# A change to a kernel

A Trainium2 kernel in raw Bass. Each change is traced through the code before it is run; then its result is given, and at the end why.

## The inputs

The reference program's inputs, by name, type and shape:

~~~text
x: float32 [32, 128, 128]
ctx_1024: float32 [32, 77, 128]
g_xattn: float32 [1]
g_ffn: float32 [1]
L0_xattn_w_q: float32 [128, 128]
L0_xattn_w_k: float32 [128, 128]
L0_xattn_w_v: float32 [128, 128]
L0_xattn_w_o: float32 [128, 128]
L0_ffn_sW1: float32 [1, 128, 512]
L0_ffn_sb1: float32 [1, 512]
L0_ffn_sW2: float32 [1, 512, 128]
L0_ffn_sb2: float32 [1, 128]
L0_ffn_rW1: float32 [15, 128, 256]
L0_ffn_rb1: float32 [15, 256]
L0_ffn_rW2: float32 [15, 256, 128]
L0_ffn_rb2: float32 [15, 128]
L0_ffn_gW: float32 [128, 15]
L0_ffn_gb: float32 [15]
~~~

## The kernel

This version passes the check below. Parts that the changes do not touch are left out, as marked.

~~~python
import math
from contextlib import ExitStack
import concourse.bass as bass
from concourse import mybir
P = 128
F32 = mybir.dt.float32
F32R = mybir.dt.float32r
I32 = mybir.dt.int32
U32 = mybir.dt.uint32
ALU = mybir.AluOpType
ACT = mybir.ActivationFunctionType
AX = mybir.AxisListType
EPS = 1e-5
def flamingo_kernel(nc, x, ctxT, g_xattn, g_ffn, wqT, wkT, wvT, woT, w1_chunks, b1_cols, sW2, w2_experts, b2, sb2,
                    gW, gb, ident, picks, consts, out):
    B, S, D = x.shape
    KP = ctxT.shape[1] // B
# ... lines 18 to 25 left out
    GB = 4
    NG = B // GB
    GT = GB * S
    GK = GB * KP
    EP = gW.shape[1]
    E = EP - 1
    NCH = w1_chunks.shape[1]
    CR, CS = 2, 4
    K = 3
    SCALE = float(DK) ** -0.5
    HALF = NG // 2
    BT = HALF * GT
    BLK = 256
    BC = BLK // P
    NX = NY = 4
    NF = BT * K // BLK
    NT = E + 1
    NB = NF + NT // 2
    NU = 2 * NB
# ... lines 45 to 47 left out
    assert NF == (NX - 1) * NW and NB % NX == 0
    AREA = 4096
    SPARE = (E - 1) * AREA + BT + 2 * BLK
    HALF_ROWS = (E + 1) * AREA
# ... lines 52 to 57 left out
    PAD_ROWS = 4
    AMONG = 2
    PADS = P // (BT // BLK * PAD_ROWS)
    TABLE = 3
    MOVES = 3
    EXT = E + 1
    ROW = D + EXT
# ... lines 65 to 68 left out
    xd = [nc.dram_tensor(f"rows_by_expert{h}", [HALF_ROWS, (ROW, D)[h]], F32) for h in range(2)]
    qd = nc.dram_tensor("q_split", [2, P, 2, GT], F32)
    kd = nc.dram_tensor("k_split", [2, P, 2, GK], F32)
    yd = nc.dram_tensor("outs_by_block", [NB * BLK, D], F32)
    zd = nc.dram_tensor("outs_by_token", [HALF * BACK_ROWS, D], F32)
    def paired(u):
        return u % NX == PAIRED
    def rounds(r, n):
        return n * (2 * 16 if r == PAIRED else 16)
    def top_slot(r):
        return r % 2 if r < HALF else 2 + r - HALF
    def wholes(u):
        return u + 1 - (u + 1) // NX
    with ExitStack() as ctx:
        def sb(name, shape, dt=F32):
            return ctx.enter_context(nc.sbuf_tensor(name, shape, dt))
        def sem(name):
            return ctx.enter_context(nc.semaphore(name))
        def xn2(n):
            return xn2_half[n * P // BT][:, n % (BT // P), :]
        x_all = sb("x_all", [P, B, D])
        xn2_flat = sb("xn2_flat", [P, BT // P * ROW + BT // P * D])
        xn2_sent = xn2_flat[:, 0:BT // P * ROW].rearrange("p (b d) -> p b d", d=ROW)
        xn2_half = [xn2_sent[:, :, 0:D], xn2_flat[:, BT // P * ROW:].rearrange("p (b d) -> p b d", d=D)]
        w2_all = sb("w2_all", [P, E * CR * P])
        xn = w2_all[:, 0:GT].rearrange("p (b d) -> p b d", b=GB)
        xnT = w2_all[:, GT:2 * GT]
        k_parts = w2_all[:, 2 * GT:2 * GT + 2 * GK].bitcast(F32R).rearrange("p (m k) -> p m k", m=2)
        ctx_buf = w2_all[:, 2 * GT + 2 * GK:2 * GT + 4 * GK].rearrange("p (u k) -> p u k", u=2)
        w_qT, w_kT, w_vT = (w2_all[:, 2 * GT + 4 * GK + i * P:2 * GT + 4 * GK + (i + 1) * P] for i in range(3))
# ... lines 99 to 104 stand in the diff
        sb2_bc = sb("sb2_bc", [P, D])
        gw_sb = sb("gw_sb", [P, EP])
        gb_bc = sb("gb_bc", [P, E])
        con = sb("con", [P, consts.shape[1]])
        after = con[:, 0:P]
        expert_rows = con[0:EP, P:2 * P]
        at = 2 * P
        expert_iota = con[:, at:at + E]
        expert_base = con[:, at + E:at + 2 * E]
        at += 2 * E
        before_rows, through_rows, own_rows, before_units = (con[:, at + i * E:at + (i + 1) * E] for i in range(4))
        at += 4 * E
        floors = con[:, at:at + 2]
        pair_vals, unit_vals, expert_vals, odd_unit = ([con[:, at + 2 + i:at + 3 + i] for i in n] for n in (range(3), range(3, 5), range(5, 10), range(10, 11)))
        at += 13
        slot_iota = con[:, at:at + SLOTS]
        unit_iota = con[:, at + SLOTS:at + SLOTS + NT]
        spare_words = con[0:1, at + SLOTS + NT:at + SLOTS + NT + 3]
        pad_steps = con[:, at + SLOTS + NT + 3:at + SLOTS + NT + 3 + PADS]
        at += SLOTS + NT + 3 + PADS
        token_places = con[:, at:at + BT // P]
        after_r = sb("after_r", [P, P], F32R)
        ones_r = sb("ones_r", [P, P], F32R)
        ident_sb = sb("ident_sb", [P, P])
        ident_r = sb("ident_r", [P, P], F32R)
        half_pow = sb("half_pow", [P, GB])
        gelu_probe = sb("gelu_probe", [P, 2])
        gates = sb("gates", [P, 2])
        tanh_g = sb("tanh_g", [P, 2])
        zeros = sb("zeros", [P, PAD_ROWS * ROW])
# ... lines 135 to 141 left out
        k_heads = sb("k_heads", [P, 2, HG, HQ, GB, KP], F32R)
        w1_ring = sb("w1_ring", [P, PAIRED, 2, CR, P], F32R)
        pair_w1 = sb("pair_w1", [P, 2, CR, P])
        max_cols = sb("max_cols", [P, 2, H], F32R)
        v_pad = sb("v_pad", [P, 2, GB * H // 2 * VP])
        probs = sb("probs", [P, 2, H * S])
        oT = sb("oT", [P, 2, 2 * S])
        r_den = sb("r_den", [P, H // 2, 2])
        on = sb("on", [P, 2, D])
        onT = sb("onT", [P, 2, S])
        x2T = sb("x2T", [P, GT])
        scored = sb("scored", [P, GB, E + 8])
        logits = scored[:, :, 0:E]
        top = scored[:, :, E:E + 8]
        top_at = sb("top_at", [P, 2 + HALF, GB, 8], U32)
        late_shifted = sb("late_shifted", [P, 2 * GB, E + K])
        shifted, expd = (late_shifted[:, i * GB:(i + 1) * GB] for i in range(2))
        total, inverse = (sb(n, [P, 2 * GB]) for n in ("total", "inverse"))
        picked = sb("picked", [P, GB, K, E])
        chosen = sb("chosen", [P, 2, GB + 1, EP], F32R)
        seen = sb("seen", [P, 2, EP], F32R)
        placed = sb("placed", [P, GB, K, E])
        row_of = sb("row_of", [P, NG, GB * K], I32)
        gate_of = sb("gate_of", [P, B, K])
        counts = sb("counts", [EP, 2])
        filled = sb("filled", [P, 3])
        slot_of = sb("slot_of", [P, 3])
        block_at = sb("block_at", [P, SLOTS])
        unit_at = sb("unit_at", [P, NT])
        block_words = sb("block_words", [1, 2 * NW, 3], I32)
        pad_at = sb("pad_at", [P, 2 * PADS], I32)
        moved = sb("moved", [P, MOVES, E])
        place_of = oT[:].rearrange("p u t -> p (u t)")[:, 2 * 2 * S - NB * BC:2 * 2 * S].bitcast(I32).rearrange("p (u c) -> p u c", c=BC)
        where, past = (m.rearrange("p (t k e) -> p t k e", k=K, e=E) for m in (x2T[:, 0:GB * HALF // 2 * K * E],
                                                                              oT[:].rearrange("p u t -> p (u t)")[:, 0:GB * HALF // 2 * K * E]))
        move = placed[:].rearrange("p b k e -> p (b k e)")[:, 0:GB * HALF // 2 * K].rearrange("p (t k) -> p t k", k=K)
        back_row = sb("back_row", [P, HALF, GB * K], I32)
        k_flat = k_heads[:].rearrange("p u g h b k -> p (u g h b k)")
        s_hi, s_lo = ([k_flat[:, 2 * m * GT + r * GT:2 * m * GT + (r + 1) * GT] for r in range(2)] for m in range(2))
        picks_raw = xn2_flat[KS:KT, 0:HQ * GK]
        picks_r = w1_ring[KS:KT].rearrange("p r m c f -> p (r m c f)")[:, 0:HQ * GK]
        w1_now = [w1_ring[:, r] for r in range(PAIRED)]
        q_flat = q_parts[:].rearrange("p m t -> p (m t)")
        xs_hi, xs_lo = ([q_flat[:, (2 * m + r) * BLK:(2 * m + r + 1) * BLK] for r in range(2)] for m in range(2))
        x_rows = [[raw_flat[:, r * BC * ROW:r * BC * ROW + BC * d].rearrange("p (c d) -> p c d", c=BC) for r in range(NX)] for d in (ROW, D)]
        p_flat = probs[:].rearrange("p r t -> p (r t)")
        b2_all = p_flat[:, 0:E * D]
        y_flat = p_flat[:, H * S:2 * H * S]
        y_rows = [y_flat[:, r * BLK:(r + 1) * BLK].rearrange("p (c d) -> p c d", c=BC) for r in range(NY)]
        hid = [y_flat[:, (NY + r * CR) * BLK:(NY + (r + 1) * CR) * BLK].rearrange("p (c t) -> p c t", c=CR) for r in range(2)]
        hid_s = [p_flat[:, r * CS * GT:(r + 1) * CS * GT].rearrange("p (c t) -> p c t", c=CS) for r in range(2)]
        v_flat = v_pad[:].rearrange("p u c -> p (u c)")
        GBACK = GB * K * D
        back_k = k_flat[:, 4 * GT:4 * GT + 5 * GBACK].bitcast(F32)
        back_q = q_stack[:].bitcast(F32).rearrange("p u g t -> p (u g t)")
        back = [b.rearrange("p (m d) -> p m d", m=GB * K) for b in [back_k[:, r * GBACK:(r + 1) * GBACK] for r in range(HALF)]
                + [v_flat[:, r * GBACK:(r + 1) * GBACK] for r in range(2)] + [back_q[:, r * GBACK:(r + 1) * GBACK] for r in range(2)]]
        HELD_K = 5 * GBACK // BLK
        held = [h.rearrange("p (c d) -> p c d", c=BC) for h in [back_k[:, u * BLK:(u + 1) * BLK] for u in range(HELD_K)]
                + [back_q[:, 2 * GBACK + u * BLK:2 * GBACK + (u + 1) * BLK] for u in range(NB - HELD_K)]]
        mixed = v_flat[:, 2 * GBACK:2 * GBACK + GT].rearrange("p (b d) -> p b d", b=GB)
        xs_whole = v_flat[:, 2 * GBACK + GT:2 * GBACK + GT + BLK]
        psum = ctx.enter_context(nc.psum_tensor("psum", [P, 8, 512], F32))
        s_ps = [psum[:, 0, :], psum[:, 1, :]]
        st_ps = [psum[:, 2, :], psum[:, 3, :]]
        m_ps = psum[0:HQ, 4, :]
        a_ps = psum[:, 6, :]
        t_ps = psum[:, 7, 0:2 * S]
        onT_ps = psum[:, 7, 2 * S:3 * S]
        y_ps = psum[:, 7, 3 * S:4 * S]
# ... lines 212 to 229 left out
        pads_in = [sem(f"pads{h}_in") for h in range(2)]
# ... lines 231 to 276 left out
        t2_done = sem("t2_done")
# ... lines 278 to 301 left out
        w1_ready = sem("w1_ready")
# ... lines 303 to 347 left out
        def _(sp):
# ... lines 349 to 372 left out
                    for b in range(2):
                        sp.wait_ge(q0_in[b], 3 * 16)
                elif g >= 3:
                    sp.wait_ge(q_in[g % 2], q_loaded(g - 2))
                sp.dma_start(qd[g % 2], q_parts[:].bitcast(F32)).then_inc(q_sent, 16)
            def zero_q(g, done):
                sp.dma_start(q_stack[KS:KT, g % 2].bitcast(F32).rearrange("p g (b s) -> p (g b) s", b=GB), zero_rows[KS:KT, :].bitcast(F32).unsqueeze(1).broadcast_to([HQ, HG * GB, S])
                             ).then_inc(done, 16)
            def first_q(b, r):
                m = r % 2
                sp.dma_start(q_stack[r * GR:(r + 1) * GR, 0, :, b * 2 * S:(b + 1) * 2 * S].bitcast(F32),
                             qd[0].rearrange("(g p) m t -> m p g t", g=HG)[m, :, :, b * 2 * S:(b + 1) * 2 * S]).then_inc(q0_in[b], 16)
            def load_q(g):
                if g >= 2:
                    sp.wait_ge(st_done, (g - 1) * GB * HG)
                if g >= 2:
                    zero_q(g, q_in[g % 2])
                sp.wait_ge(q_sent, g * 16)
                for r, m in enumerate((0, 1, 0)):
                    sp.dma_start(q_stack[r * GR:(r + 1) * GR, g % 2].bitcast(F32), qd[g % 2].rearrange("(g p) m t -> m p g t", g=HG)[m]
                                 ).then_inc(q_in[g % 2], 16)
            def load_w1(p):
                ends = min(p * 4 + 4, NCH)
                if p >= 2:
                    sp.wait_ge(w1_ready, p - 1)
                sp.dma_start(w_raw[:, p % 2, 0:ends - p * 4, :], w1_chunks[:, p * 4:ends, :]).then_inc(w_raw_in[p % 2], 16)
            words, unit_pairs, experts = {}, {}, {}
            def load_rows(u):
                half, v = divmod(u, NB)
# ... lines 402 to 408 stand in the diff
                if v % NX == 0:
                    _, (words[u // NX], pairs, experts[u // NX]) = nc.values_load_multi_w_load_instructions(
                        block_words[0:1, u // NX, :], engines=[mybir.EngineType.SP], min_val=0, max_val=(1 << 24) - 1, skip_runtime_bounds_check_because=WORD_BOUND)
                    unit_pairs[u // NX] = nc.s_assert_within(pairs, 0, (1 << 18) - 1, skip_runtime_bounds_check_because=PAIR_BOUND)
                if u >= NX:
                    sp.wait_ge(turned, u - NX + 1)
                    sp.wait_ge(targeted, min(u - NX + 1, NB))
                if not paired(u):
                    word = words[u // NX]
                    code = word % 256 if v % NX == 0 else word // (1 << 8) % 256 if v % NX == 1 else word // (1 << 16)
                    sp.dma_start(x_rows[half][u % NX], xd[half][bass.ds(code * BLK, BLK), :].rearrange("(p c) d -> p c d", c=BC)).then_inc(rows_in[u % NX], 16)
                    return
                for code, i in ((unit_pairs[u // NX] % 512, 0), (unit_pairs[u // NX] // 512, 1)):
                    sp.dma_start(x_rows[half][PAIRED][:, i, :], xd[half][bass.ds(code * P, P), :]).then_inc(rows_in[PAIRED], 16)
            def load_pair_w1(q):
                if q >= 1:
                    sp.wait_ge(l1_done, q * NX * CR)
                for i in range(2):
                    e = nc.s_assert_within(experts[q] // (1 << 4 * (PAIRED + i)) % 16, 0, E - 1, skip_runtime_bounds_check_because=EXPERT_BOUND)
                    sp.dma_start(pair_w1[:, i], w1_chunks[:, bass.ds(e * CR + CS, CR), :]).then_inc(pair_w1_in, 16)
            def load_w2(i):
                if i == 0:
                    sp.wait_ge(xT_done, NG)
                    sp.wait_ge(q_done, NG)
                    sp.wait_ge(v_done, NG)
                    sp.wait_ge(k_sent, NG * 16)
                part = slice(i * E * CR * P // 3, (i + 1) * E * CR * P // 3)
                sp.dma_start(w2_all[:, part], w2_experts[:, part]).then_inc(w2_in, 16)
            load_x(0)
# ... lines 438 to 458 left out
            sp.wait_ge(q_lo_ready, 1)
            sp.dma_start(qd[0][:, 1, 0:2 * S], q_parts[:, 1, 0:2 * S].bitcast(F32)).then_inc(q0_lo_sent, 16)
            sp.wait_ge(q0_hi_sent, 16)
            first_q(0, 0)
            sp.wait_ge(q0_lo_sent, 16)
            first_q(0, 1)
            send_k(1)
            sp.wait_ge(q0_rest_sent, 16)
            for r in range(3):
                first_q(1, r)
            sp.wait_ge(k_zeroed, 2)
            load_picks(1)
            load_k(1, 0, 3 * HQ)
            send_q(1)
            load_ctx(2)
            load_q(1)
            load_x(3)
            for p in range(2):
                load_w1(p)
            for dst, src in ((gb_bc[:], gb.rearrange("(a e) -> a e", a=1).partition_broadcast(P)),
                             (sb2_bc[:], sb2.partition_broadcast(P)), (gw_sb[:], gW), (con[:], consts), (b1c[:], b1_cols),
                             (w2_shared[:], sW2.rearrange("(c p) d -> p c d", p=P))):
                sp.dma_start(dst, src).then_inc(moe_in, 16)
            for t in range(B):
                g, o = divmod(t, GB)
                if t >= 1:
                    sp.wait_ge(s_done, t * HG)
                if (t - 2) % 3 == 0 and 2 <= (t - 2) // 3 + 1 < PIECES:
# ... lines 487 to 494 stand in the diff
                    load_q(g + 1)
                if o == 1 and g + 4 < NG:
                    load_x(g + 4)
                if o == 1 and g + 3 < NG:
                    load_ctx(g + 3)
                if o == 2 and g + 2 < NG:
                    send_q(g + 2)
                if o == 3 and g + 2 < NG:
                    send_k(g + 2)
                if 25 <= t < 28:
                    load_w2(t - 25)
            for u in range(NX):
                load_rows(u)
            load_pair_w1(0)
            sp.wait_ge(av_done, B - 1)
            sp.dma_start(b2_all, b2.partition_broadcast(P)).then_inc(b2_in, 16)
            def store_rows(u):
                half, v = divmod(u, NB)
                sp.wait_ge(y_ready, u + 1)
                if half == 0:
                    if u == 0:
                        sp.wait_ge(st_done, B * HG)
                    sp.dma_start(held[u], y_rows[u % NY]).then_inc(rows_out[u % NY], 16)
                    return
                at = (NF + v // NX if paired(u) else v - v // NX) * BLK
                dst = yd[at:at + BLK, :].rearrange("(c p) d -> p c d" if paired(u) else "(p c) d -> p c d", c=BC)
                sp.dma_start(dst, y_rows[u % NY]).then_inc(rows_out[u % NY], 16)
            for u in range(NX, NU):
# ... lines 523 to 532 stand in the diff
            sp.wait_ge(results_out, NB * BC * 16)
            for j in range(HALF):
                sp.dma_start(back[j], zd[j * BACK_ROWS:(j + 1) * BACK_ROWS, :].rearrange("(p m) d -> p m d", p=P)).then_inc(back_in[j], 16)
            for j in range(NG - 1):
                sp.wait_ge(combined, (j + 1) * K)
                sp.dma_start(out[j * GB:(j + 1) * GB, :, :].rearrange("b t d -> t b d"), x_all[:, j * GB:(j + 1) * GB, :]).then_inc(out_done, 16)
            for b in range(GB):
                sp.wait_ge(combined, (NG - 1) * K + (b + 1) * K)
                sp.dma_start(out[B - GB + b, :, :], x_all[:, B - GB + b, :]).then_inc(out_done, 16)
            sp.wait_ge(out_done, (NG - 1 + GB) * 16)
        @block.gpsimd
        def _(pool):
            pool.memset(half_pow[:], -0.5)
            pool.memset(zeros[:], 0.0).then_inc(zeroed, 1)
            pool.memset(chosen[:].bitcast(F32), 0.0)
            pool.memset(ones_r[:].bitcast(F32), 1.0).then_inc(zeroed, 1)
            pool.wait_ge(zeroed, 2)
            nc.gpsimd.tensor_copy(zero_rows[:], zeros[:, 0:P]).then_inc(zeroed, 1)
            def pow1(g):
                pool.wait_ge(ln1_step, 2 * g + 2)
                if g >= 1:
                    pool.wait_ge(xn_ready, g * GB)
                nc.gpsimd.tensor_scalar(var1[:], mv1[:, :, 1:2].rearrange("p b a -> p (b a)"), EPS, None, ALU.add).then_inc(var1_ready, 1)
                pool.wait_ge(var1_ready, g + 1)
                nc.gpsimd.tensor_tensor(rstd1[:], var1[:], half_pow[:], ALU.pow).then_inc(ln1_rstd, 1)
            def pow2(r):
                pool.wait_ge(ln2_step, r + 1)
                if r >= 1:
                    pool.wait_ge(xn2_ready, r * GB)
                nc.gpsimd.tensor_scalar(var2[:], mv2[:, :, 1:2].rearrange("p b a -> p (b a)"), EPS, None, ALU.add).then_inc(var2_ready, 1)
                pool.wait_ge(var2_ready, r + 1)
                nc.gpsimd.tensor_tensor(rstd2[:], var2[:], half_pow[:], ALU.pow).then_inc(ln2_rstd, 1)
            def scatter(r, first, end):
                half = r // HALF
                if first == 0:
                    pool.wait_ge(rows_placed, r + 1)
                    if half == 0:
                        pool.wait_ge(marked, r + 1)
                        pool.wait_ge(marks_sent, 2)
                for m in range(first, end):
                    n = r * GB + m // K
                    nc.gpsimd.indirect_dma_start(xd[half][:, :], bass.IndirectOffsetOnAxis(ap=row_of[:, r, m:m + 1], axis=0),
# ... lines 575 to 583 stand in the diff
            pool.memset(q_stack[KS:P, 0].bitcast(F32), 0.0).then_inc(q_zeroed, 1)
            pool.wait_ge(q_zeroed, 1)
            pool.wait_ge(k_zeroed, 1)
            pool.wait_ge(k_half_zeroed, 1)
            pool.wait_ge(k_sent, 16)
            for hh in range(HQ):
                pool.dma_start(k_heads[2 * GR + hh * DK:2 * GR + (hh + 1) * DK, 0, :, hh].bitcast(F32).rearrange("p g b k -> p g (b k)"),
                               kd[0].rearrange("(g h p) m c -> m h p g c", g=HG, h=HQ)[1, hh]).then_inc(k0_rest_in, 16)
            pow1(1)
            pool.wait_ge(q_lo_ready, 1)
            pool.dma_start(qd[0][:, :, 2 * S:4 * S], q_parts[:, :, 2 * S:4 * S].bitcast(F32)).then_inc(q0_rest_sent, 16)
            pool.wait_ge(ln1_rstd, 2)
            pool.memset(probs[P // 2:P, 0], 0.0).then_inc(probs_zeroed[0], 1)
            pool.wait_ge(probs_zeroed[0], 1)
            pool.memset(k_heads[:, 1].bitcast(F32), 0.0).then_inc(k_zeroed, 1)
            pool.wait_ge(k_zeroed, 2)
            pool.memset(q_stack[KS:P, 1].bitcast(F32), 0.0).then_inc(q_zeroed, 1)
            pool.wait_ge(q_zeroed, 2)
            pool.memset(probs[P // 2:P, 1], 0.0).then_inc(probs_zeroed[1], 1)
            pool.wait_ge(probs_zeroed[1], 1)
            for t in range(B):
                g, o = divmod(t, GB)
                r = g - 2
                if t == 0:
                    pow1(2)
                if o == 3 and g + 3 < NG:
                    pow1(g + 3)
                if o == 2 and g >= 1:
                    pow2(g - 1)
                if t in (TABLE_AT + 2, TABLE_AT + 3):
                    for i in range(PADS // 2):
                        pad_rows(0, (t - TABLE_AT - 2) * (PADS // 2) + i)
                s = r if o == 3 else r - 1
                if s >= 0:
# ... lines 618 to 620 left out
                    if t < B - 1:
                        pool.wait_ge(exp_done, t * HG + 2)
                        pool.wait_ge(max_done, (t + 1) * HG + 3)
                        scatter(s, m + 1, m + 2)
                        pool.wait_ge(exp_done, t * HG + 4)
                        scatter(s, m + 2, m + 3)
            def send_result(n):
                u, c = divmod(n, BC)
                if c == 0:
                    pool.wait_ge(rows_out[u % NY], 16 * (u // NY + 1))
                    pool.wait_ge(targeted, u + 1)
                nc.gpsimd.indirect_dma_start(zd[:, :], bass.IndirectOffsetOnAxis(ap=place_of[:, u, c:c + 1], axis=0), held[u][:, c, :], None,
                                             bounds_check=HALF * BACK_ROWS - 1, oob_is_err=False).then_inc(results_out, 16)
            def gather(n):
                i, m = divmod(n, GB * K)
                j = HALF + i
                if n == 0:
                    pool.wait_ge(st_done, B * HG)
                    pool.wait_ge(av_done, B)
                    pool.wait_ge(back_step, BACK)
                    for q in range(NY):
                        pool.wait_ge(rows_out[q], 16 * NW * 2)
                if j < NG - 1:
                    k, b = divmod(m, GB)
                else:
                    b, k = divmod(m, K)
                nc.gpsimd.indirect_dma_start(back[j][:, k * GB + b, :], None, yd[:, :],
                                             bass.IndirectOffsetOnAxis(ap=back_row[:, i, b * K + k:b * K + k + 1], axis=0)).then_inc(back_in[j] if j < NG - 1 else last_in[b], 16)
            later = [(NG - 3, m) for m in range(1, GB * K)] + [(r, m) for r in (NG - 2, NG - 1) for m in range(GB * K)]
            for n, (r, m) in enumerate(later):
                if r == NG - 1 and m == 0:
# ... lines 652 to 661 stand in the diff
                gather(n)
        @block.scalar
        def _(act):
            def lead_k(g):
                act.wait_ge(k_done, g + 1)
                if g >= 1:
                    act.wait_ge(k_sent, g * 16)
                nc.scalar.activation(k_parts[:, 0, :], front_bank(g, 0)[:, 0:GK], ACT.Copy).then_inc(k_hi_ready, 1)
            def xT_leaves(g):
                act.wait_ge(xT_done, g + 1)
                nc.scalar.activation(xnT[:], front_bank(g, 1), ACT.Copy).then_inc(xT_out, 1)
            def lead_q(g):
                act.wait_ge(q_done, g + 1)
                if g == 1:
                    act.wait_ge(q0_hi_sent, 16)
                    act.wait_ge(q0_lo_sent, 16)
                    act.wait_ge(q0_rest_sent, 16)
                elif g >= 2:
                    act.wait_ge(q_sent, (g - 1) * 16)
                nc.scalar.activation(q_parts[:, 0, :], front_bank(g, 2), ACT.Copy).then_inc(q_hi_ready, 1)
            def apply1(g, first, end):
                act.wait_ge(shift1_ready, g + 1)
                if g >= 1:
                    act.wait_ge(xT_done, g)
                for b in range(first, end):
                    ins = nc.scalar.activation(xn[:, b, :], x_all[:, g * GB + b, :], ACT.Identity, bias=shift1[:, b:b + 1], scale=rstd1[:, b:b + 1])
                ins.then_inc(xn_ready, end - first)
            def apply2(r, first, end):
                act.wait_ge(shift2_ready, r + 1)
# ... lines 691 to 702 left out
            def max_rows(n):
                act.wait_ge(mT_done, n + 1)
                b, u = n % GB, n // GB % 2
                nc.scalar.activation(q_stack[KS:KT, u, :, b * S:(b + 1) * S], m_ps.rearrange("h (g s) -> h g s", g=HG), ACT.Copy).then_inc(m_ready, 1)
# ... lines 707 to 713 left out
            def oT_leaves(n):
# ... lines 715 to 717 left out
                nc.scalar.activation(oT[:, n % 2, :], a_ps[:, 0:2 * S], ACT.Copy).then_inc(oT_ready, 1)
            def onT_leaves(n):
                act.wait_ge(t2_done, n + 1)
# ... lines 721 to 723 left out
            def lead_w1(p):
                chunks = slice(p * 4, min(p * 4 + 4, NCH))
                act.wait_ge(w_raw_in[p % 2], (p // 2 + 1) * 16)
                nc.scalar.activation(w1[:, 0, chunks, :], w_raw[:, p % 2, 0:chunks.stop - p * 4, :], ACT.Copy).then_inc(w1_lead, 1)
# ... lines 728 to 740 left out
            act.dma_start(qd[0][:, 0, 0:2 * S], q_parts[:, 0, 0:2 * S].bitcast(F32)).then_inc(q0_hi_sent, 16)
            apply1(1, 0, GB)
            act.wait_ge(q0_hi_sent, 16)
            act.dma_start(q_stack[2 * GR:3 * GR, 0, :, 0:2 * S].bitcast(F32), qd[0].rearrange("(g p) m t -> m p g t", g=HG)[0, :, :, 0:2 * S]
# ... lines 745 to 751 left out
            for t in range(B):
# ... lines 753 to 783 left out
            def lead_rows(u):
# ... lines 785 to 787 left out
                nc.scalar.activation(xs_hi[u % 2], psum[:, u % 2, 0:BLK], ACT.Copy).then_inc(xs_hi_ready, 1)
# ... lines 789 to 796 left out
            def gelu(u):
                half, v = divmod(u, NB)
                of = [expert(u, i) for i in range(2 if paired(u) else 1)]
                size = BLK // len(of)
# ... lines 801 to 812 left out
            onT_leaves(B - 2)
            oT_leaves(B - 1)
            act.wait_ge(tanh_done, 1)
            nc.scalar.activation(gelu_probe[:], tanh_g[:], ACT.Gelu)
            for u in range(NU):
                gelu(u)
                if u == 0:
                    onT_leaves(B - 1)
# ... lines 821 to 854 left out
        def _(dve):
# ... lines 856 to 884 left out
            def trail_w1(p):
                chunks = slice(p * 4, min(p * 4 + 4, NCH))
                dve.wait_ge(w1_lead, p + 1)
                nc.vector.tensor_tensor(w1[:, 1, chunks, :], w_raw[:, p % 2, 0:chunks.stop - p * 4, :], w1[:, 0, chunks, :].bitcast(F32),
                                        ALU.subtract).then_inc(w1_ready, 1)
# ... lines 890 to 898 left out
            def normalise(n):
                dve.wait_ge(r_ready, n + 1)
                if n >= 2:
                    dve.wait_ge(t2_done, n - 1)
                nc.vector.tensor_tensor(on[:, n % 2, :].rearrange("q (s h d) -> q s h d", h=2, d=DK),
# ... lines 904 to 941 left out
            def mark(r):
# ... lines 943 to 947 left out
                with nc.allow_low_precision(reason="zeros and ones"):
                    nc.vector.tensor_reduce(chosen[:, r % 2, 0:GB, 0:E], picked[:].rearrange("p b k e -> p b e k"), AX.X, ALU.add).then_inc(route_step, 1)
            def place(r):
# ... lines 951 to 953 left out
                if r < HALF:
                    dve.wait_ge(picks_round, 1)
                    nc.vector.scalar_tensor_tensor(xn2_sent[:, r * GB:(r + 1) * GB, D:D + E], picked[:, :, 2, :], 2.0, picked[:, :, 1, :],
# ... lines 957 to 983 left out
            def table(h, step):
# ... lines 985 to 988 left out
                elif step == 1:
                    dve.wait_ge(expanded, h + 1)
                    nc.vector.tensor_tensor(pad_at[:, h * PADS:(h + 1) * PADS], ps[:, 2:3].broadcast_to([P, PADS]), pad_steps, ALU.add).then_inc(pads_ready, 1)
# ... lines 992 to 994 left out
                elif step == 2:
                    dve.wait_ge(slotted, h + 1)
                    nc.vector.tensor_copy(slot_of[:], ps[:, 4:7]).then_inc(slot_out, 1)
                    if h == 1:
                        to_whole, past_whole, first_past = (moved[:, i, :] for i in range(MOVES))
                        nc.vector.tensor_tensor(to_whole, ps[:, 64:64 + E], expert_base, ALU.subtract).then_inc(moves_ready, 1)
                        nc.vector.tensor_scalar(past_whole, ps[:, 80:80 + E], float(NF * BLK + (NT - 1) * P), None, ALU.add).then_inc(moves_ready, 1)
# ... lines 1002 to 1012 left out
            def trail_rows(u):
                if paired(u):
                    dve.wait_ge(turned, u + 1)
                    dve.wait_ge(l1_done, (u - 1) * CR)
                    nc.vector.tensor_copy(xs_whole, psum[:, u % 2, 0:BLK]).then_inc(xs_lo_ready, 1)
                    return
                dve.wait_ge(xs_hi_ready, wholes(u))
                nc.vector.tensor_tensor(xs_lo[u % 2], psum[:, u % 2, 0:BLK], xs_hi[u % 2].bitcast(F32), ALU.subtract).then_inc(xs_lo_ready, 1)
# ... lines 1021 to 1023 left out
            def target(u):
                of = [expert(u, i) for i in range(2 if paired(u) else 1)]
                size = BC // len(of)
                got = x_rows[0][u % NX]
                for i, e in enumerate(of):
                    some = slice(i * size, (i + 1) * size)
                    ins = nc.vector.scalar_tensor_tensor(place_of[:, u, some].unsqueeze(2), got[:, some, bass.ds(e + D, 1)], float(GB),
                                                         got[:, some, ROW - 1:ROW], ALU.mult, ALU.add)
                ins.then_inc(targeted, 1)
            def stage(u):
                q = u // NX
                if u % NB == 0:
                    dve.wait_ge(table_ready, TABLE * (u // NB + 1))
# ... lines 1037 to 1043 left out
                nc.vector.tensor_copy(w1_now[u % NX], w1[:, :, bass.ds(expert(u) * CR + CS, CR), :]).then_inc(staged, 1)
            def rows_result(u):
# ... lines 1046 to 1051 left out
                size = BC // len(of)
                got = psum[:, 4 + u % 2 * 2, 0:BLK].rearrange("p (c d) -> p c d", c=BC)
                for i, e in enumerate(of):
                    ins = nc.vector.tensor_tensor(y_rows[u % NY][:, i * size:(i + 1) * size, :], got[:, i * size:(i + 1) * size, :],
                                                  b2_all[:, bass.ds(e * D, D)].unsqueeze(1).broadcast_to([P, size, P]), ALU.add)
# ... lines 1057 to 1083 left out
            for t in range(B):
                g, o = divmod(t, GB)
                ahead = g + 2 < NG
                if t + 1 < B:
# ... lines 1088 to 1105 left out
                if t + 1 < B:
# ... lines 1107 to 1130 left out
                if t >= B - NX + 1:
                    stage(t - (B - NX + 1))
# ... lines 1133 to 1136 left out
                if t == 3:
# ... lines 1138 to 1142 left out
                    nc.vector.tensor_copy(xn2_sent[:, :, ROW - 1:ROW], token_places.unsqueeze(2)).then_inc(marks_sent, 1)
                    nc.vector.memset(zeros[:].rearrange("p (c d) -> p c d", d=ROW)[:, :, ROW - 1:ROW], float(NOWHERE)).then_inc(marks_sent, 1)
                    nc.vector.tensor_scalar(sb2_bc[:], sb2_bc[:], tanh_g[:, 1:2], None, ALU.mult).then_inc(sb2_scaled, 1)
            def back_rows(step):
# ... lines 1147 to 1151 left out
                if step == 0:
                    dve.wait_ge(moves_ready, MOVES)
                    dve.wait_ge(rows_placed, NG)
                    dve.wait_ge(t1_done, B)
# ... lines 1156 to 1171 left out
                    ins = nc.vector.tensor_tensor(back_row[:, groups, :].rearrange("p j (b k) -> p (j b) k", b=GB), row, move, ALU.add)
                ins.then_inc(back_step, 1)
            def add_base(j):
                dve.wait_ge(xn2_ready, (j + 1) * GB)
                dve.wait_ge(sb2_scaled, 1)
                group = x_all[:, j * GB:(j + 1) * GB, :]
                nc.vector.tensor_tensor(group, group, sb2_bc[:].unsqueeze(1).broadcast_to([P, GB, D]), ALU.add).then_inc(base_added, 1)
            def combine_last(b):
                j, t = NG - 1, B - GB + b
                dve.wait_ge(last_in[b], K * 16)
                dve.wait_ge(s_added, NG)
                if b == 0:
                    dve.wait_ge(gate_step, (NG - 1) * 3)
                for k in range(K):
                    if k >= 1:
                        dve.wait_ge(combined, j * K + b * K + k)
                    nc.vector.scalar_tensor_tensor(x_all[:, t, :], back[j][:, k * GB + b, :], gate_of[:, t, k:k + 1], x_all[:, t, :],
                                                   ALU.mult, ALU.add).then_inc(combined, 1)
            def combine(j, k):
                dve.wait_ge(back_in[j], 16 if j < HALF else GB * K * 16)
                if k == 0:
                    dve.wait_ge(s_added, j + 1)
                    dve.wait_ge(gate_step, min(j + 1, NG - 1) * 3)
                else:
                    dve.wait_ge(combined, j * K + k)
                for b in range(GB):
                    t = j * GB + b
                    ins = nc.vector.scalar_tensor_tensor(x_all[:, t, :], back[j][:, k * GB + b, :], gate_of[:, t, k:k + 1], x_all[:, t, :],
                                                         ALU.mult, ALU.add)
# ... lines 1201 to 1206 stand in the diff
            choose(NG - 2)
            invert(B - 1)
            normalise(B - 1)
            for u in range(NU):
                if u + 2 < NU:
# ... lines 1212 to 1217 stand in the diff
                    stats2_of(B - 1)
                if u == 1:
                    var2_of(NG - 1)
                if u == 2:
                    mark(NG - 2)
                if u == 3:
                    shift2_of(NG - 1)
                if u == 4:
                    place(NG - 2)
                    rows(NG - 2)
                if u == 5:
                    weigh(NG - 2)
                if u == 9:
                    add_bias(NG - 1)
                    largest(NG - 1)
                if u == 10:
                    indices(NG - 1)
                if u == 11:
                    mark(NG - 1)
                if u == 13:
                    place(NG - 1)
                    rows(NG - 1)
                if u == 14:
# ... lines 1241 to 1249 stand in the diff
                    back_rows(u - NB - 10)
            def trail_shared(j):
                dve.wait_ge(s_hi_ready, j + 1)
                nc.vector.tensor_tensor(s_lo[j % 2], psum[:, j % 2, :], s_hi[j % 2].bitcast(F32), ALU.subtract).then_inc(s_lo_ready, 1)
            def add_shared(j):
                dve.wait_ge(s_l2, j + 1)
                if j >= 1:
                    dve.wait_ge(s_added, j)
                group = slice(j * GB, (j + 1) * GB)
                normed = xn2_half[j // HALF][:, j % HALF * GB:(j % HALF + 1) * GB, :]
                nc.vector.tensor_tensor(mixed, psum[:, 4 + j % 2 * 2, :].rearrange("p (b d) -> p b d", b=GB), normed, ALU.add).then_inc(s_mixed, 1)
                dve.wait_ge(s_mixed, j + 1)
                if j == 0:
                    dve.wait_ge(base_added, NG)
                nc.vector.scalar_tensor_tensor(x_all[:, group, :], mixed, tanh_g[:, 1:2], x_all[:, group, :], ALU.mult, ALU.add).then_inc(s_added, 1)
            trail_shared(0)
            trail_shared(1)
            for j in range(NG):
                if j + 2 < NG:
                    trail_shared(j + 2)
                add_shared(j)
                if j == 4:
                    gates_of(NG - 2, NG, late_shifted)
                for i in ((), (), (0,), (1, 2), (3,), (4,), (), (5,))[j]:
                    for k in range(K):
                        combine(i, k)
            for k in range(K):
                combine(NG - 2, k)
# ... lines 1278 to 1280 left out
        def _(pe):
# ... lines 1282 to 1286 left out
            def front_x(g):
# ... lines 1288 to 1292 left out
                for b in range(GB):
                    ins = nc.tensor.transpose(front_bank(g, 1)[:, b * S:(b + 1) * S], xn[:, b, :], ident_sb[:])
# ... lines 1295 to 1311 left out
            def scores(n, hg):
# ... lines 1313 to 1330 left out
                nc.tensor.matmul(s_ps[hg % 2][:, 0:HQ * KP].rearrange("q (h k) -> q h k", h=HQ), q_stack[:, g % 2, hg, b * S:(b + 1) * S],
                                 k_heads[:, g % 2, hg, :, b], start=True, stop=True).then_inc(s_done, 1)
            def turn_max(n):
# ... lines 1334 to 1338 left out
                for hg in range(HG):
                    ins = nc.tensor.matmul(m_ps[:, hg * S:(hg + 1) * S], max_cols[:, n % 2, hg * HQ:(hg + 1) * HQ], ident_r[:], start=True, stop=True)
                ins.then_inc(mT_done, 1)
            def scores_t(n, hg):
# ... lines 1343 to 1347 left out
                for hh in range(HQ):
                    ins = nc.tensor.matmul(st_ps[hg % 2][0:KV, hh * S:(hh + 1) * S], k_heads[:, g % 2, hg, hh, b, 0:KV],
                                           q_stack[:, g % 2, hg, b * S:(b + 1) * S], start=True, stop=True)
                ins.then_inc(st_done, 1)
            def values(n):
# ... lines 1353 to 1358 left out
                for half in range(2):
                    for hh in range(2):
                        for c in range(4):
                            pair = half * 4 + c
                            h = pair * 2 + hh
                            at = (b * H // 2 + pair) * VP + hh * (VP // 2 - DK)
                            ins = nc.tensor.matmul(a_ps[c * 32:(c + 1) * 32, half * S:(half + 1) * S], v_pad[:, g % 2, at:at + 32],
                                                   probs[:, n % 2, h * S:(h + 1) * S], start=hh == 0, stop=hh == 1)
                ins.then_inc(av_done, 1)
            def turn_o(n):
# ... lines 1369 to 1373 left out
                for half in range(2):
                    ins = nc.tensor.transpose(t_ps[:, half * S:(half + 1) * S], oT[:, n % 2, half * S:(half + 1) * S], ident_sb[:])
                ins.then_inc(t1_done, 1)
            def turn_on(n):
                pe.wait_ge(on_ready, n + 1)
                nc.tensor.transpose(onT_ps, on[:, n % 2, :], ident_sb[:]).then_inc(t2_done, 1)
# ... lines 1380 to 1382 left out
            def turn_x2(r):
# ... lines 1384 to 1390 left out
                for b in range(GB):
                    ins = nc.tensor.transpose(psum[:, 5, b * S:(b + 1) * S], xn2(r * GB + b), ident_sb[:])
                ins.then_inc(x2T_done, 1)
            def token_logits(r):
# ... lines 1395 to 1397 left out
                for b in range(GB):
                    ins = nc.tensor.matmul(logit_ps(r)[:, b * EP:(b + 1) * EP], x2T[:, b * S:(b + 1) * S], gw_sb[:], start=True, stop=True)
# ... lines 1400 to 1459 left out
            def turn_rows(u):
# ... lines 1461 to 1463 left out
                for c in range(BC):
                    ins = nc.tensor.transpose(psum[:, u % 2, c * P:(c + 1) * P], x_rows[u // NB][u % NX][:, c, 0:D], ident_sb[:])
                ins.then_inc(turned, 1)
            def layer1(u):
# ... lines 1468 to 1472 left out
                for c in range(CR):
                    if u >= 1:
                        pe.wait_ge(gelu_done, (u - 1) * CR + c + 1)
                    ps = psum[:, 2 + c, 0:BLK]
# ... lines 1477 to 1485 left out
            def read_expert(u):
                if u % NB == 0:
                    pe.wait_ge(table_ready, TABLE * (u // NB + 1))
# ... lines 1489 to 1493 left out
            def layer2(u):
# ... lines 1495 to 1500 left out
                for b in range(BC):
# ... lines 1502 to 1506 left out
            for t in range(B):
                g, o = divmod(t, GB)
                ahead = g + 2 < NG
                if t + 1 < B:
# ... lines 1511 to 1530 left out
                if t + 1 < B:
# ... lines 1532 to 1539 left out
                if t + 1 < B:
# ... lines 1541 to 1558 left out
            turn_on(B - 2)
            values(B - 1)
            project(B - 2)
            token_logits(NG - 2)
            layer1(0)
            turn_o(B - 1)
            for u in range(NU):
# ... lines 1566 to 1570 left out
                if u == 0:
                    turn_on(B - 1)
                layer2(u)
                if u == 0:
                    project(B - 1)
# ... lines 1576 to 1586 left out
            def turn_shared(j):
                if j >= 2:
                    pe.wait_ge(s_lo_ready, j - 1)
                for b in range(GB):
                    ins = nc.tensor.transpose(psum[:, j % 2, b * S:(b + 1) * S], xn2(j * GB + b), ident_sb[:])
                ins.then_inc(s_turned, 1)
            def layer1_shared(j):
                pe.wait_ge(s_lo_ready, j + 1)
                for c in range(CS):
# ... lines 1596 to 1600 left out
                    nc.tensor.matmul(ps, w1[:, 0, c, :], s_hi[j % 2], start=True, stop=False)
                    nc.tensor.matmul(ps, w1[:, 0, c, :], s_lo[j % 2], start=False, stop=False)
                    nc.tensor.matmul(ps, w1[:, 1, c, :], s_hi[j % 2], start=False, stop=True).then_inc(s_l1, 1)
# ... lines 1604 to 1625 left out
def kernel(**inputs):
# ... lines 1627 to 1646 left out
    data["gW"] = np.concatenate([data["gW"], np.zeros((d, 1), np.float32)], axis=1)
    half = data["x"].shape[0] * data["x"].shape[1] // 2
    size = 256
    per = half // size
    whole, units = half * 3 // size, experts + 1
    real = rows < experts * per
    after = rows[:, None] < rows[None]
# ... lines 1654 to 1657 left out
    spare = (experts - 1) * area + half + 2 * size
# ... lines 1659 to 1665 left out
    pad_rows = 4
    steps = P // per
    pad_steps = rows[:, None] % per * steps + np.arange(0, steps, pad_rows)[None]
    of = rows[:, None] // per
    counted = [size * (of < iota[None]), -size * (of <= iota[None]), size * (of == iota[None]), -P * (of < iota[None])]
    token = np.arange(half // P)
# ... lines 1672 to 1684 left out
~~~

## The check

Each version is built for the chip and then run in the instruction-level simulator with its race detector on. The run must end, and the outputs must be finite and agree with the reference within bounds. A version can fail by a data race, a semaphore race, a deadlock, NaN or inf, wrong values, a read of memory that it has not written, or a refusal by the build. The simulator fills memory that was never written with NaN and refuses most reads of bytes that still belong to an earlier tile.

## Change 1, to the kernel above

~~~diff
--- before.py
+++ after.py
@@ -99,6 +99,7 @@
         w_oT = sb("w_oT", [P, P])
         w1 = sb("w1", [P, 2, NCH, P], F32R)
         raw_flat = sb("raw_flat", [P, NX * BC * ROW])
+        any_rows = w1[:, 0, 0:PADS * PAD_ROWS, :].rearrange("p c f -> p (c f)").bitcast(F32)
         w_raw = raw_flat[:, 0:2 * 4 * P].rearrange("p (r c f) -> p r c f", r=2, c=4)
         b1c = sb("b1c", [P, CS + E * CR])
         w2_shared = sb("w2_shared", [P, CS, P])
@@ -402,7 +403,7 @@
                 if v == 0:
                     sp.wait_ge(table_ready, TABLE * (half + 1))
                     sp.wait_ge(scattered[half], HALF * GB * K * 16)
-                    sp.wait_ge(pads_in[half], PADS * 16)
+                    sp.wait_ge(pads_in[half], (PADS, 1)[half] * 16)
                     sp.wait_ge(spare_in, 2 * 16)
                 if u == 0:
                     sp.wait_ge(w1_ready, PIECES)
@@ -487,8 +488,9 @@
                     load_w1((t - 2) // 3 + 1)
                 if t == 5:
                     sp.wait_ge(marks_sent, 2)
+                    sp.wait_ge(w1_ready, 1)
                     for h in range(2):
-                        sp.dma_start(xd[h][SPARE:SPARE + BLK, :].rearrange("(p c) d -> p (c d)", c=BC), zeros[:, 0:BC * (ROW, D)[h]]
+                        sp.dma_start(xd[h][SPARE:SPARE + BLK, :].rearrange("(p c) d -> p (c d)", c=BC), zeros[:, 0:BC * ROW] if h == 0 else any_rows[:, 0:BC * D]
                                      ).then_inc(spare_in, 16)
                 if o == 0 and 1 <= g < NG - 1:
                     load_k(g + 1, 0, 12)
@@ -523,10 +525,10 @@
                 if u == NX:
                     load_rows(u)
                     load_rows(u + 1)
+                if u % NX == 2:
+                    load_pair_w1(u // NX)
                 if u + 2 < NU:
                     load_rows(u + 2)
-                if u % NX == 2:
-                    load_pair_w1(u // NX)
                 store_rows(u - NY)
             for u in range(NU - NY, NU):
                 store_rows(u)
@@ -575,9 +577,11 @@
                                                  xn2_sent[:, n, :] if half == 0 else xn2(n), None).then_inc(scattered[half], 16)
             def pad_rows(h, i):
                 pool.wait_ge(pads_ready, h + 1)
+                if h == 1:
+                    pool.wait_ge(w1_ready, PADS)
                 lanes = E * (BT // BLK)
                 nc.gpsimd.indirect_dma_start(xd[h][:, :], bass.IndirectOffsetOnAxis(ap=pad_at[0:lanes, h * PADS + i:h * PADS + i + 1], axis=0),
-                                             zeros[0:lanes, 0:PAD_ROWS * (ROW, D)[h]], None).then_inc(pads_in[h], 16)
+                                             zeros[0:lanes, :] if h == 0 else any_rows[0:lanes, :], None).then_inc(pads_in[h], 16)
             pool.memset(k_heads[:, 0, 0:2].bitcast(F32), 0.0).then_inc(k_zeroed, 1)
             pow1(0)
             pool.wait_ge(ln1_rstd, 1)
@@ -652,10 +656,10 @@
                     for q in range(AMONG):
                         send_result(q)
                 scatter(r, m, m + 1)
-                if n == 2:
+                if n == 7:
                     pow2(NG - 1)
-                if r == NG - 1 and m >= GB * K - PADS - 2 and m < GB * K - 2:
-                    pad_rows(1, m - (GB * K - PADS - 2))
+                if r == NG - 1 and m == GB * K - 4:
+                    pad_rows(1, 0)
             for q in range(AMONG, NB * BC):
                 send_result(q)
             for n in range(HALF * GB * K):
@@ -1201,6 +1205,8 @@
                 ins.then_inc(combined, 1)
             trail_rows(0)
             trail_rows(1)
+            target(0)
+            target(1)
             residual(B - 2)
             stats2_of(B - 2)
             add_bias(NG - 2)
@@ -1212,6 +1218,8 @@
                     trail_rows(u + 2)
                 if u + NX - 1 < NU:
                     stage(u + NX - 1)
+                if u + 2 < NB:
+                    target(u + 2)
                 rows_result(u)
                 if u == 0:
                     residual(B - 1)
@@ -1241,9 +1249,6 @@
                     weigh(NG - 1)
                 if 15 <= u < 19:
                     table(1, u - 15)
-                for n in range(3) if u == 0 else (u + 2,):
-                    if n < NB:
-                        target(n)
                 if NB + 2 <= u < NB + 2 + NG:
                     add_base(u - NB - 2)
                 if NB + 10 <= u < NB + 10 + BACK:
~~~

### Trace

1. The diff, in order.
 - New view `any_rows` over `w1[:, 0, 0:PADS * PAD_ROWS, :]`, read as F32.
 - `load_rows` waits for `(PADS, 1)[half] * 16` on `pads_in[half]`.
 - At t == 5 SP also waits `w1_ready` 1; the h = 1 spare block comes from `any_rows`.
 - `load_pair_w1(u // NX)` moves ahead of `load_rows(u + 2)`.
 - `pad_rows` for h = 1 waits `w1_ready` PADS and sends `any_rows[0:lanes, :]`.
 - `pow2(NG - 1)` moves from n == 2 to n == 7; `pad_rows(1, ..)` is called once, at m == GB*K - 4.
 - `target(0)` and `target(1)` move before `residual(B - 2)`, and `target(u + 2)` moves before `rows_result(u)`. They write `place_of`.

2. Sizes. `load_w2` at t 25 to 27 and the spare geometry fit B = 32, S = D = 128, GB = 4, NG = 8, HALF = 4. Then BT = 2048, BT/BLK = 8 and PADS = 128/(8*4) = 4. NF = 24, and `NF == (NX - 1) * NW` fits NW = 8, so NB = 32 and NB*BC = 64. PAIRED being the last slot of four fits the code in `load_rows`.

3. Is `any_rows` the right shape? It takes chunks 0 to 15 of the leading part: 16*128 = 2048 words per partition, contiguous. The h = 1 pad writes 2048 words per lane, or 16 rows of D. `pad_steps` is `rows % per * steps + arange(0, steps, pad_rows)` with per = 8 and steps = 16, so the old four calls wrote rows 0, 4, 8 and 12 onward of each lane's 16. One call from column `PADS + 0` covers the same 16 rows. The shape and range agree.

4. Are those bytes written? `trail_w1(p)` waits `w1_lead` p + 1 and increments `w1_ready`, so 1 means chunks 0 to 3 (the spare copy needs 256 words, chunks 0 and 1), and 4 means chunks 0 to 15. At t = 5, `load_w1(2)` already waits `w1_ready` 1 just above, so the new SP wait adds no cycle. The values are finite weights. Half 1 has no target marks, so padding content only produces rows that no token gathers. Closed by the two `w1_ready` waits.

5. Semaphore count for half 1: m == 8 occurs once for r = 7, giving one increment of 16, and `load_rows(32)` waits 1*16. Half 0 still calls four times and waits 64. Pool's `pads_ready` 2 comes from `table(1, 1)` at DVE u = 16. Unit rows needed before then are in half 0 and do not wait on Pool's last scatters. No cycle appears here.

6. `pow2(7)` at n = 7: `later` has 11 entries of r = 5 (n = 0 to 10), so n = 7 is r = 5, m = 8. The next group, r = 6, needs `rows_placed` 7, made at DVE u = 4, after `shift2_of(NG - 1)` at u = 3. `pow2` comes before n = 11, so Pool does not block itself.

7. SP order: at u = 6, `load_pair_w1(1)` waits `l1_done` 16, that is, layer 1 of units 0 to 3. Units 0 to 7 are already requested, and results 0 and 1 are already stored, so unit 3 does not need `load_rows(8)`. `experts[1]` was set by `load_rows(4)`. At u = 34, q = 8 uses `experts[8]`, set at u = 30 by `load_rows(32)`. Middle trip u = 18: it waits for units to 15, with rows to 19 requested. No cycle appears on the printed waits; the left-out PE lines, which raise `l1_done`, would have to confirm it.

8. Now `target`. Its whole body is printed, and it has no wait. It reads `x_rows[0][u % NX]`. For units 0 and 1, `trail_rows` waits `xs_hi_ready` 1 and 2, which follow the transposes of the rows, so the data have landed. The output is `place_of[:, u, some]`. Where is that? `oT[:]` flattened, columns `2*2*S - NB*BC` to `2*2*S`: 448 to 511. These lie in `oT[:, 1, 192:256]`. Unit 0 writes columns 448 and 449, and unit 1 writes 450 and 451.

9. Who else uses `oT[:, 1, :]` at that time? ACT: `oT_leaves(n)` writes `oT[:, n % 2, :]`, and n = B - 1 = 31 gives slot 1. PE: `turn_o(B - 1)` transposes `oT[:, 1, half * S:(half + 1) * S]`, and half = 1 covers columns 384 to 511 of the flat view. So both touch the four words that units 0 and 1 use.

10. What ordered them before? The old call came at the end of DVE's iteration u = 0, behind `residual(B - 1)`. That residual needs `project(B - 1)`, which PE issues after `turn_on(B - 1)`, and that needs `on_ready` from `normalise(B - 1)`, which needs `turn_o(B - 1)`. So the old targets came after the last reader. The moved calls lose this chain.

11. Does anything in the new place supply it? DVE issues `trail_rows(0)`, `trail_rows(1)`, `target(0)`, `target(1)`, and only later `normalise(B - 1)`. Could a left-out line before `trail_rows(0)` wait for `t1_done` B? PE issues `layer1(0)` before `turn_o(B - 1)`, and layer 1 of unit 0 consumes `xs_lo[0]`, which `trail_rows(0)` produces. Such a wait would be a cycle, so none can be there. `trail_rows(1)`, for an unpaired unit, waits only `xs_hi_ready`. ACT may have emitted `lead_rows` before or after `oT_leaves(B - 1)`; those lines are left out. Either way the PE read is unordered against the DVE write: the engines are independent processors synchronised only through semaphores, as the Trainium skill's architecture overview states. `back_rows` step 0 contains `dve.wait_ge(t1_done, B)`, for `past`, another alias of `oT`. The moved targets have no such wait.

12. Consequence: either ACT writes over the places of units 0 and 1, or `turn_o(31)` reads integers in place of attention output. `target(2)` now also precedes `rows_result(0)` and so `residual(B - 1)`; it writes columns 452 and 453 with the same exposure, unless trailing waits happen to cover it.

13. Weighing. Padding, counts, SP order and `pow2` all close. The overlap of `target(0)` and `target(1)` with the last `oT` slot follows from printed lines and is present on every schedule, because no semaphore path leads from `turn_o(B - 1)` to them. Wrong values may follow, but the race detector should meet the unordered access first. The forecast is a data race on `oT[:, 1]`.

Verdict before the run: it fails with a data race (chance of passing: 4 in 100).

### Result

The version produced NaN or inf.

~~~text
NonfiniteError: r_den has 256 nonfinite elements, 1.5625%
~~~

## Trying a fix

Steps 8 to 12 found it: `target(0)` and `target(1)` overwrite four query columns of `oT[:, 1]` before `turn_o(31)`. Four queries times eight heads give 32 bad reciprocals; broadcast over eight in `normalise`, they are the 256, 1.5625% of 128*128. The targets must follow `t1_done` B.

~~~diff
--- before.py
+++ after.py
@@ -1206,6 +1206,4 @@
             trail_rows(0)
             trail_rows(1)
-            target(0)
-            target(1)
             residual(B - 2)
             stats2_of(B - 2)
@@ -1214,4 +1212,7 @@
             invert(B - 1)
             normalise(B - 1)
+            dve.wait_ge(t1_done, B)
+            target(0)
+            target(1)
             for u in range(NU):
                 if u + 2 < NU:
~~~

`t1_done` B means the last transpose of `oT` has finished, so every write to `place_of`, `target(2)` in the loop included, follows it. `normalise(B - 1)` already needs that transpose's result, so the wait adds no cycle, and SP needs `targeted` 1 only for `load_rows(4)`. The order from unit 2 on is unchanged. The remaining risk is a second fault in the pad, `pow2` or `load_pair_w1` moves, which all close on printed lines. Chance of passing: 88 in 100.

The patched version passed the check.

The run confirms that nothing else in the change fails the check; it was not run on a chip. The recount of 256 rests partly on left-out lines: `r_den` itself holds 128*16 = 2048 elements, and the total of 128*128 needs `DK` = 8 and the broadcast of `r_den` in `normalise`, whose operand is not printed. The try said that the moves "all close on printed lines", but the bodies of `var2_of` and `shift2_of`, on which the `pow2` move rests, are left out as well. The patch cures the fault: the writes now follow `turn_o(31)`. `normalise(B - 1)` depends on that transpose already, so the explicit wait is likely redundant, and neither hunk was tested alone. Given up is the early place of `target(0)` and `target(1)`, before `residual(B - 2)`; `target(u + 2)` keeps its new place. The cause's "must follow `t1_done` B" holds only while `place_of` stays in slot 1 of `oT`.

## Why change 1 failed

The rule comes from the code: bytes shared by two names may be rewritten only after the last reader of the old contents. Before the change, the first targets stood behind `residual(B - 1)`, which depends on that read.

The step that the trace left out is numeric. Small integers read as fp32 are subnormal, and the reciprocal of such a value, or of zero if it is flushed, can be inf. A chip would be harmed too (not run), because the same SBUF bytes would be overwritten.

The trace in hindsight. Steps 8 to 10 found the right bytes, and step 12 named the outcome, "`turn_o(31)` reads integers in place of attention output", without following it through the reciprocal. Step 12 gave `target(2)` "the same exposure" unless trailing waits cover it, but the cover needs no such chance: it stands inside the loop, after `normalise(B - 1)`, which by step 10's own chain needs `turn_o(B - 1)`. The patched version leaves it there and passes. Step 7 also has a wrong number: with `CR, CS = 2, 4`, the wait `q * NX * CR` for q = 1 is `l1_done` 8, not 16. It still means layer 1 of units 0 to 3, so the step's conclusion stands.

Step 11 claimed "Either way the PE read is unordered against the DVE write", and step 13 ranked a race first on that basis. Step 11 looked only for a wait placed before the targets. `t_ps` and `y_ps` are both in `psum[:, 7, ...]`, and `residual(B - 2)`, which takes the result of `project(B - 2)`, follows the targets on DVE. The Trainium skill's PSUM page says that two engines in one bank and quadrant at once collide, so `turn_o(B - 1)`, whose waits are left out, likely waits for that residual, and with it for the targets. That would place the targets firmly before the PE read.

Their order against ACT's write in `oT_leaves(B - 1)` is not settled by the printed lines, though the nonfinite count shows that the integers landed after it in the failing run. The message shows no race, so step 13's "should meet the unordered access first" was unsupported.

To carry over. When a write into an aliased buffer moves earlier, find the buffer's last reader and ask whether the write is unordered or firmly ordered before it. In the second case, carry the wrong bit pattern through the next operations, since small integers used as fp32 denominators can give inf.
